# Early-fusion image-text transformer with attention, expert mixture and tanh-scored attention

A Trainium2 kernel in raw Bass, and a series of changes to it. Each change is traced through the code, then its result is given.

The kernel uses raw semaphores: the sync and Pool queues load data, and the tensor, scalar and vector engines each run one program that is ordered against the others by counts in `S`. In the tanh-scored attention, `build` makes one of `RND` = 8 rounds per image in banks 0 to 5, `tanhs` turns it into slot `r % 4` of `TH`, and `contract` sums rounds into bank 6. `softmax` and `softmax_exp` normalise that bank in `AL`, `keys_first` transposes it into bank 7, and `values` multiplies the copy `PT2` with `Z`. Matmuls start and complete in program order, as the Trainium skill states in "TensorE: Matmul & The Clock Gate", so an increment on the last matmul of a call covers all earlier ones. Before this stage, an expert mixture runs `up`, `silu_of`, `unweighted`, `spread_weights` and `down` over `MT` = 11 row blocks.

## The inputs

The reference program's inputs, by name, type and shape:

~~~text
x: float32 [8, 3, 128, 128]
txt: float32 [8, 128, 64]
L0_tok_Wp: float32 [768, 64]
L0_tok_bp: float32 [64]
L0_tok_W1: float32 [2, 64]
L0_tok_b1: float32 [64]
L0_tok_W2: float32 [64, 64]
L0_tok_b2: float32 [64]
L0_attn_W_alpha: float32 [64, 64]
L0_attn_W_beta: float32 [64, 64]
L0_attn_W_unary: float32 [64, 64]
L0_attn_b_unary: float32 [64]
L0_attn_W_r: float32 [64, 64]
L0_ffn_ln1_w: float32 [64]
L0_ffn_ln2_w: float32 [64]
L0_ffn_wq: float32 [64, 64]
L0_ffn_wk: float32 [32, 64]
L0_ffn_wv: float32 [32, 64]
L0_ffn_wo: float32 [64, 64]
L0_ffn_router_w: float32 [8, 64]
L0_ffn_w1: float32 [8, 170, 64]
L0_ffn_w2: float32 [8, 64, 170]
L0_ffn_w3: float32 [8, 170, 64]
L1_attn_Wt: float32 [64, 32]
L1_attn_Wx: float32 [32, 64]
L1_attn_bh: float32 [32]
L1_attn_Wa: float32 [32, 1]
L1_attn_ba: float32 [1]
L1_ffn_Wr: float32 [64, 8]
L1_ffn_br: float32 [8]
L1_ffn_W1: float32 [8, 64, 128]
L1_ffn_b1: float32 [8, 128]
L1_ffn_W2: float32 [8, 128, 64]
L1_ffn_b2: float32 [8, 64]
L1_ffn_gamma: float32 [64]
L1_ffn_beta: float32 [64]
~~~

## The kernel

This version passes the check below. Parts that the changes do not touch are left out, as marked.

~~~python
from contextlib import ExitStack
import numpy as np
import concourse.bass as bass
from concourse import mybir
ALU = mybir.AluOpType
ACT = mybir.ActivationFunctionType
F32 = mybir.dt.float32
BF16 = mybir.dt.bfloat16
X = mybir.AxisListType.X
B = 8
CH, HW, PS = 3, 128, 16
NPS = HW // PS
NPATCH = NPS * NPS
TXT = 128
N = NPATCH + TXT
D = 64
P = N // 2
NT = 2 * B
TOK = B * N
KC = CH * PS * PS // 128
PAIRS = B // 2
CW = 2 * N
NH, NKV, HD = 4, 2, 16
NE, HID = 8, 170
HALL = NE * HID
MT = -(-HALL // 128)
MPAD = MT * 128
U = 32
IB = 128 // U
NCH = P // IB
RND = 8
FE = 128
CAP = float(-(-TOK * 5 // (4 * 8)))
NEG = -1e30
EARLY = 6
QK = (5, 0)
FILLS = 13
RSQ = {}
# ... lines 39 to 59 left out
def early_fusion(nc, patches, wpatch, txt, w64_d, e1row, tok66, tok3, c128_d, b2_d, idb_d, sel_d, rep_d, mask_d, hot_d, out):
    qrows = nc.dram_tensor("qrows", (2, B, 3, P, U), BF16, kind="Internal").ap()
    with ExitStack() as ctx:
        def sb(name, shape, dt=F32):
            return ctx.enter_context(nc.sbuf_tensor(name, shape, dt))
        S = {n: ctx.enter_context(nc.semaphore(n)) for n in (
# ... lines 66 to 91 left out
        GT = sb("GT", [D, D])
        GC = sb("GC", [128, 2 * D])
        def w(name, lo=0, hi=None):
            at, n = W64[name]
            return w64[:, at + lo:at + (n if hi is None else hi)]
        def c(name):
            at, n = C128[name]
            return c128[:, at:at + n]
        ident = c("ident")
        H = sb("H", [P, NT, D])
        Z = sb("Z", [P, NT, D])
        Y = sb("Y", [P, NT, D])
        XN = sb("XN", [P, NT, D])
        HZ = sb("HZ", [P, NT, D])
        V = XN
# ... lines 107 to 112 left out
        TA = sb("TA", [128, TOK])
        TB = sb("TB", [128, TOK])
        embS = sb("embS", [D, B * NPATCH])
        ZV = sb("ZV", [D, B * D])
        PB = sb("PB", [128, B, D])
# ... lines 118 to 120 left out
        SP_ = sb("SP_", [128, 2, 2, NH, 3 * P])
# ... lines 122 to 125 left out
        PT = SP_[0:P, 1]
# ... lines 127 to 138 left out
        QA = up_sb[:, :, :, :].rearrange("p a b n -> p (a b n)")[:, 0:TOK]
# ... lines 140 to 144 left out
        RH = sb("RH", [3 * U + 6, B, 2, N], BF16)
        LQ_ = sb("LQ_", [128, B, NCH, 128], BF16)
        LQ = LQ_[0:3 * U + 6]
        TH = SP_[:, :, :, :, :].rearrange("p a b c d -> p (a b c d)")[:, 0:12 * CW].rearrange("p (s j n) -> p s j n", s=4, j=3)
        AL = headq[:, 0, :].rearrange("p (a n) -> p a n", a=2)
# ... lines 150 to 164 left out
        ps = ctx.enter_context(nc.psum_tensor("ps", [128, 8, 512], F32))
        def bank(i, rows, *dims):
            n = 1
            for x in dims:
                n *= x
            v = ps[0:rows, i, 0:n]
            if len(dims) == 2:
                v = v.rearrange("p (a b) -> p a b", a=dims[0])
            if len(dims) == 3:
                v = v.rearrange("p (a b c) -> p a b c", a=dims[0], b=dims[1])
            return v
        def mm(out_, lhsT, rhs, start=True, stop=True, **k):
            return nc.tensor.matmul(out_, lhsT, rhs, start=start, stop=stop, **k)
        def bc(ap, n):
            return ap.unsqueeze(2).to_broadcast([ap.shape[0], ap.shape[1], n])
        def after(eng, name, n):
            if not isinstance(n, int) or n > 0:
                eng.wait_ge(S[name], n)
        block = ctx.enter_context(nc.Block())
        @block.sync
        def _(sp):
            for k in range(KC):
                sp.dma_start(xP[:, k, :], patches[:, k, :]).then_inc(S["ld_x0" if k < KC // 2 else "ld_x1"], 16)
            sp.dma_start(c128[:, :], c128_d).then_inc(S["ld_c"], 16)
            sp.wait_ge(S["qp"], 1)
            for half in range(2):
                sp.dma_start(qrows[half].rearrange("b a p u -> p (b a) u"),
                             qp[:, half, :, :, :].rearrange("p b a u -> p (b a) u")).then_inc(S["st_q"], 16)
            sp.wait_ge(S["st_q"], 32)
            for b in range(B):
                for half in range(2):
                    row = 3 * U + 3 * half
                    sp.dma_start(LQ[row:row + 3, b, :, :].rearrange("o c q -> o (c q)"),
                                 qrows[half, b].rearrange("a p u -> a (p u)")).then_inc(S["ld_q" if b else "ld_q0"], 16)
            for g in range(PAIRS):
                sp.wait_ge(S["y_out"], g + 1)
# ... lines 201 to 205 left out
        def _(pool):
            pool.dma_start(idb[:, :], idb_d).then_inc(S["ld_b"], 16)
            pool.dma_start(rep[:, :], rep_d).then_inc(S["ld_b"], 16)
            pool.dma_start(sel[:, :], sel_d).then_inc(S["ld_b"], 16)
            pool.dma_start(mask[:, :], mask_d).then_inc(S["ld_b"], 16)
            pool.dma_start(RH[3 * U:3 * U + 6, :, :, :], hot_d).then_inc(S["ld_hot"], 16)
            fills = [(w64[D:128, :], 0.0), (GC[D:128, :], 0.0), (PB[D:128, :, :], 0.0), (TB[D:128, :], 0.0),
# ... lines 213 to 221 left out
            def rsqrt(n, out_, in_, eps):
                pool.wait_ge(S["var"], n)
                nc.gpsimd.tensor_scalar(out_, in_, eps, None, ALU.add).then_inc(S["veps"], 1)
                pool.wait_ge(S["veps"], n)
                half = mhalf[:, 0:out_.shape[1]]
                nc.gpsimd.tensor_tensor(out_, out_, half, ALU.pow).then_inc(S["rstd"], 1)
            def layer_rstd(name, c):
                rsqrt(RSQ[name] + c + 1, rstd[:, 4 * c:4 * c + 4], mv[:, 4 * c:4 * c + 4, 1], 1e-5)
            for g in range(PAIRS):
                layer_rstd("z1", g)
            pool.wait_ge(S["z1"], PAIRS)
            nc.gpsimd.tensor_tensor(HZ[:, :, :], H[:, :, :], Z[:, :, :], ALU.add).then_inc(S["hz1"], 1)
            for g in range(PAIRS):
                layer_rstd("z2", g)
# ... lines 236 to 241 left out
            def head_queries(g):
                after(pool, "s_mm", g * 2)
                nc.gpsimd.tensor_tensor(headq[:, :, :], QA[:, bass.ds(g * CW, CW)].unsqueeze(1).to_broadcast([128, NH, CW]),
                                        bc(c("head"), CW), ALU.mult).then_inc(S["headq"], 1)
            def values(g):
                after(pool, "y_mm", g * 2)
                nc.gpsimd.tensor_copy(Vb[:, :, :, :].rearrange("p t k e -> p (t k e)"),
                                      Vall[:, bass.ds(g * 4, 4), :, :].rearrange("p t k e -> p (t k e)")
                                      ).then_inc(S["vb"], 1)
# ... lines 251 to 262 left out
        def _(act):
# ... lines 264 to 280 left out
            nc.scalar.copy(embS[:, :], bank(4, D, B * NPATCH)).then_inc(S["emb"], 1)
            def feature_major(dst, done, ready):
                for g in range(PAIRS):
                    act.wait_ge(done, g + 1)
                    nc.scalar.copy(dst[0:D, g * CW:(g + 1) * CW], bank(g, D, CW)).then_inc(ready, 1)
            feature_major(TA, S["zT_mm"], S["zT"])
            for q in range(PAIRS):
# ... lines 288 to 315 left out
            act.wait_ge(S["lg_max"], 1)
            nc.scalar.activation(pr[:, :, :], lg[:, :, :], ACT.Exp).then_inc(S["lg_exp"], 1)
            def silu_of(g, m):
                rows = min(128, HALL - 128 * m)
                after(act, "bw", g * MT + max(m - 1, 0))
                nc.scalar.activation(silu[0:rows, m % 2, :], ps[0:rows, 3 * (m % 2), 0:CW],
                                     ACT.Silu).then_inc(S["silu"], 1)
            for m in range(MT):
                if m == EARLY:
                    act.wait_ge(S["wT_mm"], 1)
                    nc.scalar.copy(wT[:, :].rearrange("p (a b) -> p a b", a=2),
                                   ps[0:3 * NE, 5:7, :].bitcast(BF16)[:, :, 0:TOK // 2]).then_inc(S["wT"], 1)
                act.wait_ge(S["up0_mm"], m + 1)
                silu_of(0, m)
            def silus(g):
                for m in range(MT):
                    act.wait_ge(S["up_mm"], g * MT + (m + 1))
                    silu_of(g, m)
                    if m == 1:
                        out_ready(g - 1)
            def out_ready(g):
                act.wait_ge(S["dn_mm"], g * MT + MT)
                nc.scalar.copy(ym[:, :], bank(6, 128, N)).then_inc(S["ym"], 1)
            with act.Fori(1, PAIRS) as g:
                silus(g)
            out_ready(PAIRS - 1)
            feature_major(TB, S["aT_mm"], S["aT"])
            for g in range(PAIRS):
                act.wait_ge(S["k_mm"], g + 1)
                nc.scalar.activation(kb[:, g * CW:(g + 1) * CW], bank(g, 3 * U, CW), ACT.Identity,
                                     bias=c("bh")[0:3 * U]).then_inc(S["kb"], 1)
            def softmax_exp(b):
                act.wait_ge(S["amax"], b + 1)
                for k in range(2):
                    last = nc.scalar.activation(AL[:, k, :], AL[:, k, :], ACT.Exp, bias=ast[:, k, 1:2],
                                                accum_out=ast[:, k, 2:3])
                last.then_inc(S["aexp"], 1)
            def tanhs(b):
                for r in range(RND):
                    act.wait_ge(S["bld_mm"], b * RND + (r + 1))
                    after(act, "al_mm", b * RND // 2 + r // 2 - 1)
                    nc.scalar.activation(TH[:, r % 4, :, :], ps[:, 3 * (r % 2):3 * (r % 2) + 3, 0:CW],
                                         ACT.Tanh).then_inc(S["tanh"], 1)
                    if r == 3 and b > 0:
                        softmax_exp(b - 1)
            tanhs(0)
            for b in range(1, B):
                tanhs(b)
            softmax_exp(B - 1)
            feature_major(TA, S["fT_mm"], S["fT"])
            def gelus(g, experts=range(NE)):
                for e in experts:
                    act.wait_ge(S["e1_mm"], g * NE + (e + 1))
                    nc.scalar.activation(G1[:, g, e, :], ps[:, e % 4, 0:CW], ACT.Gelu).then_inc(S["gelu"], 1)
            act.wait_ge(S["rl_max"], 1)
            nc.scalar.activation(rt[:, 1, :], rt[:, 0, :], ACT.Exp, accum_out=rs[:, 1:2]).then_inc(S["rl_exp"], 1)
            gelus(0)
            act.wait_ge(S["r2max"], 1)
            nc.scalar.activation(rt[:, 4, :], rt[:, 3, :], ACT.Exp, accum_out=rs[:, 3:4]).then_inc(S["r2exp"], 1)
            gelus(1)
            act.wait_ge(S["e2exp"], 1)
            nc.scalar.activation(rs[:, 11:12], rs[:, 10:11], ACT.Exp).then_inc(S["e2exp"], 1)
            gelus(2, range(6))
            act.wait_ge(S["wdT_mm"], 1)
# ... lines 380 to 392 left out
        def _(dve):
            count = [0]
            def link(ins, base=0, beside=None):
                count[0] += 1
                ins.then_inc(S["dve"], 1)
                if beside is not None:
                    unweighted(beside)
                dve.wait_ge(S["dve"], base + count[0])
            V_ = nc.vector
            def stats(src, name, g):
                for t in range(4 * g, 4 * g + 4):
                    last = V_.bn_stats(stat[:, t, :], src[:, t, :])
                link(last)
                for t in range(4 * g, 4 * g + 4):
                    last = V_.bn_aggr(mv[:, t, :], stat[:, t, :])
                last.then_inc(S["var"], 1)
            def centre(src, dst, name, g):
                dve.wait_ge(S["var"], RSQ[name] + g + 1)
                t = slice(4 * g, 4 * g + 4)
                V_.tensor_tensor(dst[:, t, :], src[:, t, :], bc(mv[:, t, 0], D), ALU.subtract).then_inc(S["ctr"], 1)
            def scaled(dst, name, g):
                dve.wait_ge(S["rstd"], RSQ[name] + g + 1)
                dve.wait_ge(S["ctr"], CTR[name] + g + 1)
                t = slice(4 * g, 4 * g + 4)
                return V_.tensor_tensor(dst[:, t, :], dst[:, t, :], bc(rstd[:, t], D), ALU.mult)
            CTR = {name: k * PAIRS for k, name in enumerate(("z1", "z2", "z3", "z4", "y"))}
            def norm(src, dst, name, done, chunks=range(PAIRS)):
                ready = []
                for g in chunks:
                    stats(src, name, g)
                    centre(src, dst, name, g)
                    if ready:
                        scaled(dst, name, ready[-1]).then_inc(S[done], 1)
                    ready.append(g)
                scaled(dst, name, ready[-1]).then_inc(S[done], 1)
            dve.wait_ge(S["ld_w64"], 16)
            q0, v1 = W64["q"][0], W64["v"][0] + W64["v"][1]
            r0, w31 = W64["rw"][0], W64["w3"][0] + W64["w3"][1]
            V_.tensor_scalar(w64[0:D, q0:v1], w64[0:D, q0:v1], w("ln1")[0:D], None, ALU.mult)
            V_.tensor_scalar(w64[0:D, r0:w31], w64[0:D, r0:w31], w("ln2")[0:D], None, ALU.mult).then_inc(S["lnw_ready"], 1)
            dve.wait_ge(S["ld_b"], 64)
            V_.tensor_copy(LQ[0:3 * U, :, :, :].rearrange("p b c q -> p (b c) q"),
                           rep[:, :].unsqueeze(1).to_broadcast([3 * U, B * NCH, 128])).then_inc(S["rep_ready"], 1)
# ... lines 436 to 453 left out
            dve.wait_ge(S["hz1"], 1)
            V_.scalar_tensor_tensor(H[:, :, :], Y[:, :, :], 1.0 / N, HZ[:, :, :], ALU.mult, ALU.add).then_inc(S["h1"], 1)
            dve.wait_ge(S["h1"], 1)
            norm(H, Z, "z2", "z2")
# ... lines 458 to 465 left out
            for g in range(PAIRS):
                t = slice(4 * g, 4 * g + 4)
                dve.wait_ge(S["rstd"], RSQ["xn"] + g + 1)
                V_.tensor_tensor(XN[:, t, :], Z[:, t, :], bc(r2[:, t], D), ALU.mult).then_inc(S["xn"], 1)
            for g in range(PAIRS):
                dve.wait_ge(S["qk_mm"], g + 1)
# ... lines 472 to 478 left out
            def maxima(g, i, base=0):
                dve.wait_ge(S["s_mm"], g * 2 + (i + 1))
                V_.tensor_reduce(nmx[:, i, 0, :], ps[0:P, 4 * i:4 * i + 4, 0:P], axis=X, op=ALU.max)
                link(V_.tensor_reduce(nmx[:, i, 1, :], ps[0:P, 4 * i:4 * i + 4, P:3 * P], axis=X, op=ALU.max), base)
                V_.tensor_scalar(nmx[:, i, :, :], nmx[:, i, :, :], -(HD ** -0.5), None, ALU.mult).then_inc(S["nmax"], 1)
            def divide(g, i, base=0):
                dve.wait_ge(S["p_exp"], g * 2 + (i + 1))
                link(V_.reciprocal(asum[:, i, :, :], asum[:, i, :, :]), base)
                V_.tensor_tensor(Pex[:, i, :, 0:P], Pex[:, i, :, 0:P], bc(asum[:, i, 0, :], P), ALU.mult)
                V_.tensor_tensor(Pex[:, i, :, P:3 * P], Pex[:, i, :, P:3 * P], bc(asum[:, i, 1, :], N),
                                 ALU.mult).then_inc(S["pnorm"], 1)
            def residual(g, i):
                dve.wait_ge(S["pr_mm"], g * 2 + (i + 1))
                V_.tensor_tensor(Y[:, bass.ds(g * 4 + 2 * i, 2), :], bank(4 * i + 2, P, 2, D),
                                 Z[:, bass.ds(g * 4 + 2 * i, 2), :], ALU.add).then_inc(S["x2"], 1)
            def probs_0(g):
                dve.wait_ge(S["pt_mm"], g * 2 + 1)
                V_.tensor_copy(PT[:, 0, :, :], ps[0:P, 0:4, 0:3 * P]).then_inc(S["pt_sb0"], 1)
            def rows_0(g):
                dve.wait_ge(S["y_mm"], g * 2 + 1)
                V_.tensor_copy(yT[:, 0:N], ps[:, 0, 0:N]).then_inc(S["y_sb0"], 1)
            maxima(0, 0)
            b0 = count[0]
            CHB = 4
# ... lines 503 to 524 left out
            dve.wait_ge(S["rstd"], RSQ["xr"] + 1)
            V_.tensor_tensor(XN[:, :, :], Y[:, :, :], bc(r2[:, :], D), ALU.mult).then_inc(S["xr"], 1)
            link(V_.tensor_tensor(H[:, :, :], H[:, :, :], Y[:, :, :], ALU.add))
            dve.wait_ge(S["lg_mm"], 1)
            link(V_.tensor_reduce(sm[:, 0, :], bank(4, P, NT, NE), axis=X, op=ALU.max))
            V_.tensor_tensor(lg[:, :, :], bank(4, P, NT, NE), bc(sm[:, 0, :], NE), ALU.subtract).then_inc(S["lg_max"], 1)
            dve.wait_ge(S["lg_exp"], 1)
            link(V_.tensor_reduce(sm[:, 1, :], pr[:, :, :], axis=X, op=ALU.add))
            link(V_.reciprocal(sm[:, 1, :], sm[:, 1, :]))
            link(V_.tensor_tensor(pr[:, :, :], pr[:, :, :], bc(sm[:, 1, :], NE), ALU.mult))
            def unweighted(m):
                rows = min(128, HALL - 128 * m)
                dve.wait_ge(S["silu"], m + 1)
                V_.tensor_tensor(BW0[0:rows, m, :], silu[0:rows, m % 2, :], ps[0:rows, 3 * (m % 2) + 1, 0:CW],
                                 ALU.mult).then_inc(S["bw"], 1)
            rank = c("rank")[0:P].unsqueeze(1).to_broadcast([P, NT, NE])
            def first_max(src, dst, s):
                link(V_.tensor_reduce(s, src, axis=X, op=ALU.max))
                link(V_.tensor_tensor(dst, src, bc(s, NE), ALU.is_equal))
                link(V_.tensor_tensor(dst, dst, rank, ALU.mult))
                link(V_.tensor_reduce(s, dst, axis=X, op=ALU.max))
                link(V_.tensor_tensor(dst, dst, bc(s, NE), ALU.is_equal))
# ... lines 547 to 555 left out
            def split3(src, hi, mid, lo, rest):
                link(V_.tensor_copy(hi, src))
                link(V_.tensor_tensor(rest, src, hi, ALU.subtract))
                link(V_.tensor_copy(mid, rest))
                return V_.tensor_tensor(lo, rest, mid, ALU.subtract)
            split3(pr[:, :, :], wp3[:, :, 0, :], wp3[:, :, 1, :], wp3[:, :, 2, :], lg[:, :, :]).then_inc(S["wp3"], 1)
            for m in range(3, MT):
                unweighted(m)
            def add_mixture(g):
                dve.wait_ge(S["ymT_mm"], g + 1)
                V_.tensor_tensor(H[:, bass.ds(g * 4, 4), :].rearrange("p (i h) d -> p i h d", i=2),
                                 H[:, bass.ds(g * 4, 4), :].rearrange("p (i h) d -> p i h d", i=2),
                                 bank(7, P, 2, 2, D).rearrange("p h i d -> p i h d"), ALU.add).then_inc(S["h2"], 1)
            def weighted_0(m):
                rows = min(128, HALL - 128 * m)
                dve.wait_ge(S["up_mm"], m + 1)
                after(dve, "dn_mm", max(m - 1, 0))
                V_.tensor_tensor(hh[0:rows, m % 2, :], BW0[0:rows, m, :], ps[0:rows, 3 * (m % 2) + 2, 0:CW],
                                 ALU.mult).then_inc(S["hh"], 1)
# ... lines 575 to 605 left out
            def keys(g):
                cols = slice(g * CW, (g + 1) * CW)
                images = slice(2 * g, 2 * g + 2)
                def seen(ap):
                    return ap[:, cols].rearrange("p (b n) -> p b n", b=2)
                dve.wait_ge(S["kb"], g + 1)
                link(V_.tensor_copy(khi[:, cols], kb[:, cols]))
                for s in range(2):
                    V_.tensor_copy(RH[0:U, images, s, :], seen(khi[0:U]))
                link(V_.tensor_tensor(kb[:, cols], kb[:, cols], khi[:, cols], ALU.subtract))
                link(V_.tensor_copy(khi[:, cols], kb[:, cols]))
                for s in range(2):
                    V_.tensor_copy(RH[U:2 * U, images, s, :], seen(khi[U:2 * U]))
                for s in range(2):
                    last = V_.tensor_tensor(RH[2 * U:3 * U, images, s, :], seen(kb[2 * U:3 * U]),
                                            seen(khi[2 * U:3 * U]), ALU.subtract)
                last.then_inc(S["kp"], 1)
            keys(0)
            dve.wait_ge(S["q_mm"], 1)
            qv = qp[:, :, :, :, :].rearrange("p h b a u -> p b h a u")
            split3(bank(4, P, B, 2, U), qv[:, :, :, 0, :], qv[:, :, :, 1, :], qv[:, :, :, 2, :],
                   qr[:, :, :].rearrange("p (b h) u -> p b h u", h=2)).then_inc(S["qp"], 1)
            for g in range(1, PAIRS):
                keys(g)
            def softmax(b):
                dve.wait_ge(S["al_mm"], (b + 1) * RND // 2)
                V_.tensor_scalar(AL, bank(6, 128, 2, N), c("ba"), None, ALU.add).then_inc(S["al_sb"], 1)
                dve.wait_ge(S["al_sb"], b + 1)
                link(V_.tensor_reduce(ast[:, :, 0], AL, axis=X, op=ALU.max))
                V_.tensor_scalar(ast[:, :, 1], ast[:, :, 0], -1.0, None, ALU.mult).then_inc(S["amax"], 1)
                dve.wait_ge(S["aexp"], b + 1)
                link(V_.reciprocal(ast[:, :, 3], ast[:, :, 2]))
                V_.tensor_tensor(AL, AL, bc(ast[:, :, 3], N), ALU.mult).then_inc(S["pn"], 1)
                dve.wait_ge(S["pt2_mm"], b + 1)
                rows = bank(7, P, 2, 256)
                V_.tensor_copy(PT2[:, :, 0:128], rows[:, :, 0:128])
                for odd in range(2):
                    last = V_.tensor_copy(
                        PT2[:, :, 128:N].rearrange("p t (k o q) -> p t k o q", o=2, q=IB)[:, :, :, odd, :],
                        rows[:, :, 128 + 64 * odd:N + 64 * odd].rearrange("p t (k o q) -> p t k o q", o=2, q=IB)[:, :, :, odd, :])
                last.then_inc(S["pt2"], 1)
                dve.wait_ge(S["c_mm"], b + 1)
                V_.tensor_tensor(H[:, bass.ds(b * 2, 2), :], bank(7, P, 2, D), H[:, bass.ds(b * 2, 2), :],
                                 ALU.add).then_inc(S["h3"], 1)
            softmax(0)
            for b in range(1, B):
                softmax(b)
                if b % 2:
                    dve.wait_ge(S["h3"], b + 1)
                    norm(H, Z, "z4", "z4", (b // 2,))
            for g in range(PAIRS):
                dve.wait_ge(S["fT"], g + 1)
                last = V_.tensor_reduce(ms[0:D, 2 * g:2 * g + 2],
                                        TA[0:D, g * CW:(g + 1) * CW].rearrange("p (b n) -> p b n", b=2), axis=X, op=ALU.add)
            link(last)
            V_.tensor_scalar(ms[0:D, :], ms[0:D, :], 1.0 / N, None, ALU.mult).then_inc(S["msum"], 1)
            dve.wait_ge(S["rl_mm"], 1)
            link(V_.tensor_reduce(rs[:, 0:1], bank(4, B, NE), axis=X, op=ALU.max))
            V_.tensor_scalar(rt[:, 0, :], bank(4, B, NE), rs[:, 0:1], None, ALU.subtract).then_inc(S["rl_max"], 1)
            dve.wait_ge(S["rl_exp"], 1)
            link(V_.reciprocal(rs[:, 1:2], rs[:, 1:2]))
            V_.tensor_scalar(rt[:, 2, :], rt[:, 1, :], rs[:, 1:2], None, ALU.mult).then_inc(S["wd"], 1)
# ... lines 668 to 676 left out
            link(V_.tensor_scalar(rt[:, 7, :], rt[:, 4, :], rs[:, 3:4], None, ALU.mult))
            def first_max8(src, dst, s):
                link(V_.tensor_reduce(s, src, axis=X, op=ALU.max))
                link(V_.tensor_scalar(dst, src, s, None, ALU.is_equal))
                link(V_.tensor_tensor(dst, dst, c("rank")[0:B], ALU.mult))
                link(V_.tensor_reduce(rs[:, 4:5], dst, axis=X, op=ALU.max))
                link(V_.tensor_scalar(dst, dst, rs[:, 4:5], None, ALU.is_equal))
# ... lines 684 to 694 left out
            V_.tensor_tensor(dgw[:, 0:B * NE].rearrange("p (b e) -> p b e", b=B),
                             rt[:, 12, :].unsqueeze(1).to_broadcast([B, B, NE]), bc(eye, NE), ALU.mult).then_inc(S["dg"], 1)
            V_.tensor_tensor(H[:, :, :], H[:, :, :], c("beta")[0:P].unsqueeze(1).to_broadcast([P, NT, D]),
                             ALU.add).then_inc(S["hb"], 1)
            dve.wait_ge(S["wB_mm"], 1)
            link(V_.tensor_copy(wBC[:, :, :], bank(7, 128, B, NE)))
            def scale_weights(b):
                V_.tensor_tensor(W2S[:, b, :, :], c("e2").rearrange("p (e d) -> p e d", e=NE),
                                 bc(wBC[:, b, :], D), ALU.mult).then_inc(S["w2s"], 1)
            scale_weights(0)
            scale_weights(1)
            dve.wait_ge(S["wdT"], 2)
            V_.tensor_tensor(dgw[:, B * NE:].rearrange("p (b e) -> p b e", b=B),
                             b2w[:, :].unsqueeze(1).to_broadcast([B, B, D]), bc(eye, D), ALU.mult).then_inc(S["dg"], 1)
            for b in range(2, B):
                scale_weights(b)
            dve.wait_ge(S["wbc"], 1)
            V_.tensor_tensor(Z[:, :, :].rearrange("p (b h) d -> p b h d", h=2),
                             Z[:, :, :].rearrange("p (b h) d -> p b h d", h=2),
                             bBC.unsqueeze(2).to_broadcast([P, B, 2, D]), ALU.add).then_inc(S["zb"], 1)
            dve.wait_ge(S["zb"], 1)
            dve.wait_ge(S["hb"], 1)
            def with_residual(g):
                dve.wait_ge(S["o_mm"], g + 1)
                V_.tensor_tensor(Y[:, 4 * g:4 * g + 4, :].rearrange("p (i h) d -> p i h d", i=2),
                                 Z[:, 4 * g:4 * g + 4, :].rearrange("p (i h) d -> p i h d", i=2),
                                 bank(6 + g % 2, P, 2, 2, D).rearrange("p h i d -> p i h d"), ALU.add).then_inc(S["fo"], 1)
            def marked(ins):
                count[0] += 1
                ins.then_inc(S["dve"], 1)
                return count[0]
            for g in range(PAIRS + 1):
# ... lines 727 to 745 left out
                if g:
                    dve.wait_ge(S["dve"], n_gamma)
                    V_.tensor_tensor(Y[:, old, :], Y[:, old, :], H[:, old, :], ALU.add).then_inc(S["y_out"], 1)
                if g < PAIRS:
                    centre(Y, Y, "y", g)
        @block.tensor
        def _(pe):
# ... lines 753 to 766 left out
            mm(bank(4, D, B, NPATCH), t66[:, :], hid[:, :].unsqueeze(1).to_broadcast([D + 2, B, NPATCH]),
               start=False, stop=True).then_inc(S["emb_mm"], 1)
            pe.wait_ge(S["emb"], 1)
            pe.wait_ge(S["ld_c"], 16)
# ... lines 771 to 773 left out
            last.then_inc(S["embT"], 1)
            def transposes(src, ready, done, each=True):
                for g in range(PAIRS):
                    pe.wait_ge(ready, g + 1 if each else 1)
                    for t in range(4):
                        last = nc.tensor.transpose(bank(g, D, 4, P)[:, t, :], src[:, 4 * g + t, :], ident[0:P, 0:P])
                    last.then_inc(done, 1)
# ... lines 781 to 805 left out
            pe.wait_ge(S["xT"], PAIRS)
            pe.wait_ge(S["ld_b"], 64)
            for g in range(PAIRS):
                for t in range(4 * g, 4 * g + 4):
# ... lines 810 to 816 left out
            def scores(g, i):
                if i == 0:
                    pe.wait_ge(S["headq"], g + 1)
                after(pe, "x2", g * 2 + (i - 1))
                for h in range(NH):
                    for t in range(2):
                        a = i * N + t * P
                        mm(ps[0:P, 4 * i + h, t * P:t * P + (t + 1) * P], headq[:, h, a:a + P],
                           TB[:, bass.ds(g * CW + i * N, (t + 1) * P)], stop=False, skip_group_check=True)
                        last = mm(ps[0:P, 4 * i + h, 2 * t * P:(2 * t + 1) * P], idb[0:P, 0:P], mask[:, :],
                                  start=False, skip_group_check=True)
                last.then_inc(S["s_mm"], 1)
            def probs_to_keys(g, i):
                pe.wait_ge(S["pnorm"], g * 2 + (i + 1))
                for h in range(NH):
                    for at in (0, P, 2 * P):
                        last = nc.tensor.transpose(ps[0:P, 4 * i + h, at:at + P], Pex[:, i, h, at:at + P],
                                                   ident[0:P, 0:P])
                last.then_inc(S["pt_mm"], 1)
            def weigh(g, i):
                if i == 0:
                    pe.wait_ge(S["vb"], g + 1)
                pe.wait_ge(S["pt_sb1" if i else "pt_sb0"], g + 1)
                for t in range(2):
                    for h in range(NH):
# ... lines 842 to 844 left out
                last.then_inc(S["y_mm"], 1)
                pe.wait_ge(S["y_sb1" if i else "y_sb0"], g + 1)
                for t in range(2):
                    a = i * N + t * P
# ... lines 849 to 851 left out
            pe.wait_ge(S["vall"], 1)
            scores(0, 0)
            scores(0, 1)
            def attend(g):
                probs_to_keys(g, 0)
                weigh(g, 0)
                probs_to_keys(g, 1)
                scores(g + 1, 0)
                weigh(g, 1)
                scores(g + 1, 1)
            attend(0)
            with pe.Fori(1, PAIRS - 1) as g:
                attend(g)
            for i in range(2):
                probs_to_keys(PAIRS - 1, i)
                weigh(PAIRS - 1, i)
            transposes(XN, S["xr"], S["rT_mm"], each=False)
            pe.wait_ge(S["rT"], PAIRS)
            for t in range(NT):
                last = mm(bank(4, P, NT, NE)[:, t, :], TA[:, t * P:(t + 1) * P], w("rw"))
            last.then_inc(S["lg_mm"], 1)
            def up(g, m):
                rows = min(128, HALL - 128 * m)
                bk = 3 * (m % 2)
                before = g * MT + max(m - 1, 0)
                rhs = TA[:, bass.ds(g * CW, CW)]
                after(pe, "silu", before)
                mm(ps[0:rows, bk, 0:CW], w("w1", 128 * m, 128 * m + rows), rhs)
                after(pe, "bw", before)
                return mm(ps[0:rows, bk + 1, 0:CW], w("w3", 128 * m, 128 * m + rows), rhs)
            def spread_weights(g, m):
                rows = min(128, HALL - 128 * m)
                mm(ps[0:rows, 3 * (m % 2) + 2, 0:CW], sel[:, 128 * m:128 * m + rows],
                   wT[:, bass.ds(g * CW, CW)]).then_inc(S["up_mm"], 1)
            def down(g, m):
                rows = min(128, HALL - 128 * m)
                pe.wait_ge(S["hh"], g * MT + (m + 1))
                if m == 0:
                    after(pe, "ym", g)
                w2 = c("w2").rearrange("p (m d) -> p m d", m=MT)[0:rows, m, :]
                for i in range(2):
                    last = mm(ps[64 * i:64 * i + 64, 6, 0:N], w2, hh[0:rows, m % 2, i * N:(i + 1) * N],
                              start=(m == 0), stop=(m == MT - 1), skip_group_check=True)
                last.then_inc(S["dn_mm"], 1)
            def to_tokens(g):
                pe.wait_ge(S["ym"], g + 1)
                for t in range(2):
                    last = nc.tensor.transpose(bank(7, P, 2, 2 * D)[:, t, :], ym[:, t * P:(t + 1) * P], ident)
                last.then_inc(S["ymT_mm"], 1)
            pe.wait_ge(S["lg_max"], 1)
            for m in range(MT):
                if m == EARLY:
                    pe.wait_ge(S["wp3"], 1)
                    pe.wait_ge(S["ld_b"], 64)
                    for t in range(NT):
                        dst = ps[0:3 * NE, 5 + t // 8, :].bitcast(BF16)[:, (t % 8) * P:(t % 8 + 1) * P]
                        last = nc.tensor.transpose(dst, wp3[:, t, :, :].rearrange("p a e -> p (a e)"), idb[0:P, 0:P])
                    last.then_inc(S["wT_mm"], 1)
                up(0, m).then_inc(S["up0_mm"], 1)
            pe.wait_ge(S["wT"], 1)
            for m in range(MT):
                if m >= 2:
                    down(0, m - 2)
                spread_weights(0, m)
            def mixture(g):
                down(g - 1, MT - 2)
                for m in range(MT):
                    up(g, m)
                    if m == 0:
                        down(g - 1, MT - 1)
                    if m >= 2:
                        down(g, m - 2)
                    spread_weights(g, m)
                    if m == 4:
                        to_tokens(g - 1)
# ... lines 927 to 931 left out
            transposes(Z, S["z3"], S["aT_mm"])
            pe.wait_ge(S["aT"], 1)
            mm(bank(0, 3 * U, CW), w("wx"), TB[:, 0:CW]).then_inc(S["k_mm"], 1)
            pe.wait_ge(S["aT"], PAIRS)
            for t in range(NT):
                last = mm(bank(4, P, NT, U)[:, t, :], TB[:, t * P:(t + 1) * P], w("wt"))
            last.then_inc(S["q_mm"], 1)
            for g in range(1, PAIRS):
                mm(bank(g, 3 * U, CW), w("wx"), TB[:, g * CW:(g + 1) * CW]).then_inc(S["k_mm"], 1)
            pe.wait_ge(S["ld_hot"], 16)
            pe.wait_ge(S["rep_ready"], 1)
            pe.wait_ge(S["kb"], PAIRS)
            was = c("was").rearrange("p (r u) -> p r u", r=RND)
            def build(b, r):
                after(pe, "tanh", b * RND + (r - 1))
                for j in range(3):
                    last = mm(ps[:, 3 * (r % 2) + j, 0:CW],
                              LQ[:, bass.ds(b, 1), RND * j + r, :].rearrange("p o q -> p (o q)"),
                              RH[:, bass.ds(b, 1), :, :].rearrange("p o s n -> p (o s n)"))
                last.then_inc(S["bld_mm"], 1)
            def contract(b, r):
                pe.wait_ge(S["tanh"], b * RND + (r + 2))
                if r == 0:
                    after(pe, "al_sb", b)
                for k, n in ((0, 0), (0, 1), (0, 2), (0, 3), (0, 4), (0, 5), (1, 2), (1, 3), (1, 0), (1, 1), (1, 4), (1, 5)):
                    quadrant = (n + 2 * k) % 4 if n > 3 else n
                    j, half = n % 3, n // 3
                    last = mm(ps[32 * quadrant:32 * quadrant + 32, 6, N * (n // 4):N * (n // 4) + N], was[:, r + k, :],
                              TH[:, (r + k) % 4, j, half * N:(half + 1) * N], start=(r + k == 0 and n < 4),
                              stop=(r + k >= RND - 2), skip_group_check=True)
                last.then_inc(S["al_mm"], 1)
            def keys_first(b):
                pe.wait_ge(S["pn"], b + 1)
                for t in range(2):
                    for k in range(2):
                        last = nc.tensor.transpose(bank(7, P, 2, 256)[:, t, 128 * k:128 * k + 128],
                                                   AL[:, k, t * P:(t + 1) * P], ident)
                last.then_inc(S["pt2_mm"], 1)
            def values(b):
                pe.wait_ge(S["pt2"], b + 1)
                for q in range(2):
                    for t in range(2):
                        last = mm(bank(7, P, 2, D)[:, q, :], PT2[:, t, q * P:(q + 1) * P],
                                  Z[:, bass.ds(b * 2 + t, 1), :].rearrange("p o d -> p (o d)"),
                                  start=(t == 0), stop=(t == 1))
                last.then_inc(S["c_mm"], 1)
            def image(b):
                later = b > 0
                if b % 2 == 0:
                    pe.wait_ge(S["kp"], b // 2 + 1)
                if b == 0:
                    pe.wait_ge(S["ld_q0"], 32)
                if b == 1:
                    pe.wait_ge(S["ld_q"], 32 * (B - 1))
                for r in range(0, RND, 2):
                    build(b, r)
                    build(b, r + 1)
                    if later and r == RND - 2:
                        keys_first(b - 1)
                    if r:
                        contract(b, r - 2)
                    elif later:
                        contract(b - 1, RND - 2)
                    if later and r == RND - 2:
                        values(b - 1)
            for b in range(B):
                image(b)
            contract(B - 1, RND - 2)
            keys_first(B - 1)
            values(B - 1)
            transposes(Z, S["z4"], S["fT_mm"])
            def hidden(g, experts=range(NE)):
                for e in experts:
                    after(pe, "gelu", g * NE + (e - 3))
                    mm(ps[:, e % 4, 0:CW], w("e1", e * FE, (e + 1) * FE), TA[:, g * CW:(g + 1) * CW]
                       ).then_inc(S["e1_mm"], 1)
            pe.wait_ge(S["ld_row"], 16)
            pe.wait_ge(S["msum"], 1)
            mm(bank(4, B, NE), ms[:, :], w("wr")).then_inc(S["rl_mm"], 1)
            hidden(0)
            pe.wait_ge(S["wd"], 1)
            mm(bank(5, B, NE), ones[0:B, 0:B], rt[:, 2, :]).then_inc(S["ld_mm"], 1)
            hidden(1)
            hidden(2, range(6))
            pe.wait_ge(S["wd"], 2)
            nc.tensor.transpose(bank(5, NE, B), rt[:, 12, :], ident[0:B, 0:B]).then_inc(S["wdT_mm"], 1)
            hidden(2, range(6, NE))
            pe.wait_ge(S["dg"], 1)
            mm(bank(7, 128, B * NE), ones[0:B, :], dgw[:, 0:B * NE]).then_inc(S["wB_mm"], 1)
            pe.wait_ge(S["wdT"], 1)
# ... lines 1022 to 1028 left out
            def mix(g):
                after(pe, "oT", g - 1)
                for i in range(2):
                    pe.wait_ge(S["w2s"], g * 2 + i + 1)
                    for e in range(NE):
                        last = mm(ps[64 * i:64 * i + 64, 4 + g % 2, 0:N], W2S[:, 2 * g + i, e, :],
                                  G1[:, g, e, i * N:(i + 1) * N],
                                  start=(e == 0), stop=(e == NE - 1), skip_group_check=True)
                last.then_inc(S["e2_mm"], 1)
            def mixed_to_tokens(g):
                pe.wait_ge(S["oT"], g + 1)
                after(pe, "fo", g - 1)
                for t in range(2):
                    last = nc.tensor.transpose(bank(6 + g % 2, P, 2, 2 * D)[:, t, :], oT[:, g % 2, t * P:(t + 1) * P],
                                               ident)
                last.then_inc(S["o_mm"], 1)
# ... lines 1045 to 1050 left out
_ARGS = ("patches", "wpatch", "txt", "w64", "e1row", "tok66", "tok3", "c128", "b2", "idb", "sel", "rep", "mask", "hot")
def _layout(x, txt, L0_tok_Wp, L0_tok_bp, L0_tok_W1, L0_tok_b1, L0_tok_W2, L0_tok_b2, L0_attn_W_alpha,
# ... lines 1053 to 1058 left out
    def zeros(*s):
        return np.zeros(s, f)
# ... lines 1061 to 1064 left out
    def heads(wt, per, halves):
        o = zeros(D, 128)
        for h in range(NH):
            rows = wt[(h // per) * HD:(h // per + 1) * HD]
            for n, swap in enumerate(halves):
                at = 32 * h + n * HD
                o[:, at:at + HD] = (np.concatenate([rows[HD // 2:], rows[:HD // 2]]) if swap else rows).T
        return o
# ... lines 1073 to 1088 left out
    cos = np.tile(np.cos(ang), (half, 1))
    sin = np.tile(np.sin(ang) * np.where(np.arange(HD) < HD // 2, -1, 1)[:, None], (half, 1))
# ... lines 1091 to 1120 left out
def kernel(**inputs):
# ... lines 1122 to 1126 left out
    for name in _ARGS:
        arrays[f"in_{name}_dram"] = d[name]
        args.append(nc.dram_tensor(f"in_{name}_dram", d[name].shape, mybir.dt.from_np(d[name].dtype),
                                   kind="ExternalInput").ap())
    args.append(nc.dram_tensor("out_dram", (B, N, D), F32, kind="ExternalOutput").ap())
# ... lines 1132 to 1135 left out
~~~

## The check

Each version is built for the chip and then run in the instruction-level simulator with its race detector on. The run must end, and the outputs must be finite and agree with the reference within bounds. A version can fail by a data race (a PSUM bank conflict among them), a semaphore race, a deadlock, NaN or inf, wrong values, a read of memory that it has not written, or a refusal by the build. The simulator fills memory that was never written with NaN and refuses most reads of bytes that still belong to an earlier tile.

## Change 1, to the kernel above

~~~diff
--- before.py
+++ after.py
@@ -950,22 +950,22 @@
                               RH[:, bass.ds(b, 1), :, :].rearrange("p o s n -> p (o s n)"))
                 last.then_inc(S["bld_mm"], 1)
             def contract(b, r):
-                pe.wait_ge(S["tanh"], b * RND + (r + 2))
+                pe.wait_ge(S["tanh"], b * RND + (r + 1))
                 if r == 0:
                     after(pe, "al_sb", b)
-                for k, n in ((0, 0), (0, 1), (0, 2), (0, 3), (0, 4), (0, 5), (1, 2), (1, 3), (1, 0), (1, 1), (1, 4), (1, 5)):
-                    quadrant = (n + 2 * k) % 4 if n > 3 else n
-                    j, half = n % 3, n // 3
-                    last = mm(ps[32 * quadrant:32 * quadrant + 32, 6, N * (n // 4):N * (n // 4) + N], was[:, r + k, :],
-                              TH[:, (r + k) % 4, j, half * N:(half + 1) * N], start=(r + k == 0 and n < 4),
-                              stop=(r + k >= RND - 2), skip_group_check=True)
+                for j in range(3):
+                    for s in range(2):
+                        n = j + 3 * s
+                        last = mm(ps[32 * (n % 4):32 * (n % 4) + 32, 6, N * (n // 4):N * (n // 4) + N], was[:, r, :],
+                                  TH[:, r % 4, j, s * N:(s + 1) * N], start=(r == 0 and n < 4), stop=(r == RND - 1),
+                                  skip_group_check=True)
                 last.then_inc(S["al_mm"], 1)
             def keys_first(b):
                 pe.wait_ge(S["pn"], b + 1)
                 for t in range(2):
-                    for k in range(2):
-                        last = nc.tensor.transpose(bank(7, P, 2, 256)[:, t, 128 * k:128 * k + 128],
-                                                   AL[:, k, t * P:(t + 1) * P], ident)
+                    nc.tensor.transpose(bank(7, P, 2, N)[:, t, 0:128], AL[:, 0, t * P:(t + 1) * P], ident)
+                    last = nc.tensor.transpose(bank(7, P, 2, N)[:, t, 128:N], AL[0:64, 1, t * P:(t + 1) * P],
+                                               ident[0:64, 0:64])
                 last.then_inc(S["pt2_mm"], 1)
             def values(b):
                 pe.wait_ge(S["pt2"], b + 1)
@@ -983,20 +983,21 @@
                     pe.wait_ge(S["ld_q0"], 32)
                 if b == 1:
                     pe.wait_ge(S["ld_q"], 32 * (B - 1))
-                for r in range(0, RND, 2):
+                for r in range(RND):
                     build(b, r)
-                    build(b, r + 1)
-                    if later and r == RND - 2:
-                        keys_first(b - 1)
-                    if r:
+                    if r >= 2:
                         contract(b, r - 2)
                     elif later:
-                        contract(b - 1, RND - 2)
-                    if later and r == RND - 2:
+                        contract(b - 1, RND - 2 + r)
+                    if later and r == 6:
+                        keys_first(b - 1)
+                    if later and r == 7:
                         values(b - 1)
-            for b in range(B):
+            image(0)
+            for b in range(1, B):
                 image(b)
             contract(B - 1, RND - 2)
+            contract(B - 1, RND - 1)
             keys_first(B - 1)
             values(B - 1)
             transposes(Z, S["z4"], S["fT_mm"])
~~~

The tensor engine now contracts one round per contract call, incrementing al_mm each time, and keys_first transposes 128 then 64 rows into bank 7 at stride N. Two things are to be checked: whether softmax's wait on al_mm at (b + 1) * RND // 2 covers every contract of image b, and whether keys_first leaves bank 7 in the layout softmax copies into PT2.

`contract` now issues six matmuls for one round and ends with one `last.then_inc(S["al_mm"], 1)`, so an image gives 8 increments. `softmax(0)` still waits for `(b + 1) * RND // 2` = 4, and `contract(0, 3)` supplies the fourth. In `image(0)` the tensor engine goes on to `build(0, 6)` and `contract(0, 4)`. The latter waits only for `tanh`, because its `al_sb` wait applies only at `r == 0`.

So round 4 writes bank 6 while `V_.tensor_scalar(AL, bank(6, 128, 2, N), ...)` reads all its partitions, and no semaphore orders the two. The Trainium skill, "PSUM — Partial Sum Buffer", says that two engines in one bank and quadrant at once collide, whatever bytes they touch.

`keys_first` puts `t` = 1 at columns 192 to 383 of bank 7, while `rows = bank(7, P, 2, 256)` takes it from column 256 and takes `odd` columns for `t` = 0 from 192. This second fault would spoil `PT2`. It is met later, because `keys_first` waits for `pn`, which `softmax` raises after its bank 6 read.

Verdict: it fails with a data race.

Result: the version failed with a data race.

~~~text
PsumBankConflict: PSUM bank conflict (core 0): DVE READ(ps) and the earlier PE WRITE(ps) both use PSUM bank 6, partitions 0-31, and nothing orders them: the earlier instruction is PE instruction #793 and engine DVE is only synchronized with PE instructions through #786. Two engines may not access one 2048-byte PSUM bank within the same 32-partition quadrant at the same time, reads included and whether or not their bytes overlap (here partitions 0-31 on PE and 0-127 on DVE): the bank is one single-ported RAM per partition and the hardware does not arbitrate. On trn2 the NEFF runs to completion and NRT reports TRAINIUM_NC_ERROR_TYPE_PSUM_COLLISION (NRT_EXEC_COMPLETED_WITH_ERR, code 1004), a colliding read can return corrupted data and a colliding Activation or DVE write is mostly dropped; measured for every pairing of a PE write, an Activation read or write and a DVE read or write in one block, clean across quadrants and across banks. Order the two with a semaphore wait, or put them on different banks. (neuron-cc's scheduler fences such pairs, in a pass concourse does not run; Tile serializes the accesses to each PSUM bank.)
[cut]
~~~

## Change 2, to the kernel above

This one passes the check and is taken as given; a later change starts from it.

~~~diff
--- before.py
+++ after.py
@@ -346,10 +346,9 @@
                                      bias=c("bh")[0:3 * U]).then_inc(S["kb"], 1)
             def softmax_exp(b):
                 act.wait_ge(S["amax"], b + 1)
-                for k in range(2):
-                    last = nc.scalar.activation(AL[:, k, :], AL[:, k, :], ACT.Exp, bias=ast[:, k, 1:2],
-                                                accum_out=ast[:, k, 2:3])
-                last.then_inc(S["aexp"], 1)
+                nc.scalar.activation(AL[:, 0, :], AL[:, 0, :], ACT.Exp, bias=ast[:, 0, 1:2], accum_out=ast[:, 0, 2:3])
+                nc.scalar.activation(AL[0:64, 1, :], AL[0:64, 1, :], ACT.Exp, bias=ast[0:64, 1, 1:2],
+                                     accum_out=ast[0:64, 1, 2:3]).then_inc(S["aexp"], 1)
             def tanhs(b):
                 for r in range(RND):
                     act.wait_ge(S["bld_mm"], b * RND + (r + 1))
@@ -628,22 +627,21 @@
             for g in range(1, PAIRS):
                 keys(g)
             def softmax(b):
-                dve.wait_ge(S["al_mm"], (b + 1) * RND // 2)
-                V_.tensor_scalar(AL, bank(6, 128, 2, N), c("ba"), None, ALU.add).then_inc(S["al_sb"], 1)
+                dve.wait_ge(S["al_mm"], b * RND + RND)
+                V_.tensor_scalar(AL[:, 0, :], ps[:, 6, 0:N], c("ba"), None, ALU.add)
+                V_.tensor_scalar(AL[0:64, 1, :], ps[0:64, 6, N:2 * N], c("ba")[0:64], None, ALU.add).then_inc(S["al_sb"], 1)
                 dve.wait_ge(S["al_sb"], b + 1)
-                link(V_.tensor_reduce(ast[:, :, 0], AL, axis=X, op=ALU.max))
-                V_.tensor_scalar(ast[:, :, 1], ast[:, :, 0], -1.0, None, ALU.mult).then_inc(S["amax"], 1)
+                V_.tensor_reduce(ast[:, 0, 0:1], AL[:, 0, :], axis=X, op=ALU.max)
+                link(V_.tensor_reduce(ast[0:64, 1, 0:1], AL[0:64, 1, :], axis=X, op=ALU.max))
+                V_.tensor_scalar(ast[:, 0, 1:2], ast[:, 0, 0:1], -1.0, None, ALU.mult)
+                V_.tensor_scalar(ast[0:64, 1, 1:2], ast[0:64, 1, 0:1], -1.0, None, ALU.mult).then_inc(S["amax"], 1)
                 dve.wait_ge(S["aexp"], b + 1)
-                link(V_.reciprocal(ast[:, :, 3], ast[:, :, 2]))
-                V_.tensor_tensor(AL, AL, bc(ast[:, :, 3], N), ALU.mult).then_inc(S["pn"], 1)
+                V_.reciprocal(ast[:, 0, 3:4], ast[:, 0, 2:3])
+                link(V_.reciprocal(ast[0:64, 1, 3:4], ast[0:64, 1, 2:3]))
+                V_.tensor_scalar(AL[:, 0, :], AL[:, 0, :], ast[:, 0, 3:4], None, ALU.mult)
+                V_.tensor_scalar(AL[0:64, 1, :], AL[0:64, 1, :], ast[0:64, 1, 3:4], None, ALU.mult).then_inc(S["pn"], 1)
                 dve.wait_ge(S["pt2_mm"], b + 1)
-                rows = bank(7, P, 2, 256)
-                V_.tensor_copy(PT2[:, :, 0:128], rows[:, :, 0:128])
-                for odd in range(2):
-                    last = V_.tensor_copy(
-                        PT2[:, :, 128:N].rearrange("p t (k o q) -> p t k o q", o=2, q=IB)[:, :, :, odd, :],
-                        rows[:, :, 128 + 64 * odd:N + 64 * odd].rearrange("p t (k o q) -> p t k o q", o=2, q=IB)[:, :, :, odd, :])
-                last.then_inc(S["pt2"], 1)
+                V_.tensor_copy(PT2[:, :, :], bank(7, P, 2, N)).then_inc(S["pt2"], 1)
                 dve.wait_ge(S["c_mm"], b + 1)
                 V_.tensor_tensor(H[:, bass.ds(b * 2, 2), :], bank(7, P, 2, D), H[:, bass.ds(b * 2, 2), :],
                                  ALU.add).then_inc(S["h3"], 1)
@@ -950,22 +948,22 @@
                               RH[:, bass.ds(b, 1), :, :].rearrange("p o s n -> p (o s n)"))
                 last.then_inc(S["bld_mm"], 1)
             def contract(b, r):
-                pe.wait_ge(S["tanh"], b * RND + (r + 2))
+                pe.wait_ge(S["tanh"], b * RND + (r + 1))
                 if r == 0:
                     after(pe, "al_sb", b)
-                for k, n in ((0, 0), (0, 1), (0, 2), (0, 3), (0, 4), (0, 5), (1, 2), (1, 3), (1, 0), (1, 1), (1, 4), (1, 5)):
-                    quadrant = (n + 2 * k) % 4 if n > 3 else n
-                    j, half = n % 3, n // 3
-                    last = mm(ps[32 * quadrant:32 * quadrant + 32, 6, N * (n // 4):N * (n // 4) + N], was[:, r + k, :],
-                              TH[:, (r + k) % 4, j, half * N:(half + 1) * N], start=(r + k == 0 and n < 4),
-                              stop=(r + k >= RND - 2), skip_group_check=True)
+                for j in range(3):
+                    for s in range(2):
+                        n = j + 3 * s
+                        last = mm(ps[32 * (n % 4):32 * (n % 4) + 32, 6, N * (n // 4):N * (n // 4) + N], was[:, r, :],
+                                  TH[:, r % 4, j, s * N:(s + 1) * N], start=(r == 0 and n < 4), stop=(r == RND - 1),
+                                  skip_group_check=True)
                 last.then_inc(S["al_mm"], 1)
             def keys_first(b):
                 pe.wait_ge(S["pn"], b + 1)
                 for t in range(2):
-                    for k in range(2):
-                        last = nc.tensor.transpose(bank(7, P, 2, 256)[:, t, 128 * k:128 * k + 128],
-                                                   AL[:, k, t * P:(t + 1) * P], ident)
+                    nc.tensor.transpose(bank(7, P, 2, N)[:, t, 0:128], AL[:, 0, t * P:(t + 1) * P], ident)
+                    last = nc.tensor.transpose(bank(7, P, 2, N)[:, t, 128:N], AL[0:64, 1, t * P:(t + 1) * P],
+                                               ident[0:64, 0:64])
                 last.then_inc(S["pt2_mm"], 1)
             def values(b):
                 pe.wait_ge(S["pt2"], b + 1)
@@ -983,20 +981,21 @@
                     pe.wait_ge(S["ld_q0"], 32)
                 if b == 1:
                     pe.wait_ge(S["ld_q"], 32 * (B - 1))
-                for r in range(0, RND, 2):
+                for r in range(RND):
                     build(b, r)
-                    build(b, r + 1)
-                    if later and r == RND - 2:
-                        keys_first(b - 1)
-                    if r:
+                    if r >= 2:
                         contract(b, r - 2)
                     elif later:
-                        contract(b - 1, RND - 2)
-                    if later and r == RND - 2:
+                        contract(b - 1, RND - 2 + r)
+                    if later and r == 6:
+                        keys_first(b - 1)
+                    if later and r == 7:
                         values(b - 1)
-            for b in range(B):
+            image(0)
+            for b in range(1, B):
                 image(b)
             contract(B - 1, RND - 2)
+            contract(B - 1, RND - 1)
             keys_first(B - 1)
             values(B - 1)
             transposes(Z, S["z4"], S["fT_mm"])
~~~

## Change 3, on top of change 2

~~~diff
--- before.py
+++ after.py
@@ -352,7 +352,7 @@
             def tanhs(b):
                 for r in range(RND):
                     act.wait_ge(S["bld_mm"], b * RND + (r + 1))
-                    after(act, "al_mm", b * RND // 2 + r // 2 - 1)
+                    after(act, "al_mm", b * RND + (r - 3))
                     nc.scalar.activation(TH[:, r % 4, :, :], ps[:, 3 * (r % 2):3 * (r % 2) + 3, 0:CW],
                                          ACT.Tanh).then_inc(S["tanh"], 1)
                     if r == 3 and b > 0:
~~~

The scalar engine's wait on al_mm in tanhs changes from a count per pair of rounds to b * RND + (r - 3). Two things are to be checked: whether that count means contract has finished reading the round previously held in TH slot r % 4, and whether the tensor engine can always issue that contract without first needing the tanh that waits for it.

`contract` runs once per round, in order, with one increment on its last matmul, so `contract(b, k)` brings `al_mm` to 8b + k + 1. Slot `r % 4` held round `r - 4`, whose call brings 8b + r - 3, exactly the new wait. For `r` below 4 in a later image the slot held round r + 4 of image b - 1, and 8(b - 1) + r + 5 is the same number. In image 0 those counts are not positive, so `after` emits no wait for slots not yet used. Matmuls complete in order, so the count proves the read done.

The awaited call is issued directly after the build two rounds before `r`. That build and the call both need `tanh` at 8b + r - 3, reached by round `r - 4`, earlier on the scalar engine. `contract(b, 0)` also needs `al_sb` at b, which `softmax(b - 1)` raises after `contract(b - 1, 7)`, without any tanh of image b. `keys_first(b - 1)` needs `softmax_exp(b - 1)`, which stands ahead of round 4's tanh. No wait leads back to the tanh that it blocks.

Verdict: it passes the check.

Result: the version passed the check.

## Change 4, on top of change 3

~~~diff
--- before.py
+++ after.py
@@ -961,9 +961,9 @@
             def keys_first(b):
                 pe.wait_ge(S["pn"], b + 1)
                 for t in range(2):
-                    nc.tensor.transpose(bank(7, P, 2, N)[:, t, 0:128], AL[:, 0, t * P:(t + 1) * P], ident)
-                    last = nc.tensor.transpose(bank(7, P, 2, N)[:, t, 128:N], AL[0:64, 1, t * P:(t + 1) * P],
-                                               ident[0:64, 0:64])
+                    for k in range(2):
+                        last = nc.tensor.transpose(bank(7, P, 2, 256)[:, t, 128 * k:128 * k + 128],
+                                                   AL[:, k, t * P:(t + 1) * P], ident)
                 last.then_inc(S["pt2_mm"], 1)
             def values(b):
                 pe.wait_ge(S["pt2"], b + 1)
~~~

keys_first goes back to transposing both halves of AL over all 128 partitions, placing them in bank 7 as two rows of 256 columns. Two things are to be checked: whether softmax's copy of bank(7, P, 2, N) into PT2 reads the columns where keys_first put each row, and whether partitions 64 to 127 of AL[:, 1, :] contribute nothing to PT2.

`keys_first` writes through `bank(7, P, 2, 256)`: `t` = 0 fills columns 0 to 255 and `t` = 1 fills 256 to 511, each with 128 columns from `AL[:, 0]` and then 128 from `AL[:, 1]`. `softmax` copies `bank(7, P, 2, N)`, so it takes `t` = 0 from 0 to 191 and `t` = 1 from 192 to 383. `pt2_mm` orders the copy after the transposes, so there is no race, but only `t` = 0 is right. `PT2[:, 1, 64:N]` receives columns 256 to 383, which are queries 0 to 127 shifted by 64. Queries 128 to 191, at columns 384 to 447, are never copied.

Of `AL[:, 1, :]`, `softmax` writes only partitions 0 to 63. Partitions 64 to 127 are left over in `headq`, which `AL` views and `head_queries` wrote over 128 partitions, so these are not never-written bytes. Their transposes for `t` = 0 land in columns 192 to 255 and become `PT2[:, 1, 0:64]`.

`values` multiplies both errors with the `Z` rows of tokens 96 to 191, so every query adds a wrong sum to `H`, and the output carries it.

Verdict: it gives wrong values.

Result: the version gave wrong values.

~~~text
output 0 (8, 192, 64): relative error 7.709e-02 (under 2e-2 is asked for); farthest at (4, 187, 25): 2.1542437076568604 for -3.1675126552581787
~~~
